# A change to a kernel

A Trainium2 kernel in raw Bass. Each change is traced through the code before it is run; then its result is given, and at the end why.

## The inputs

From the reference program:

~~~python
kernel_name = 'mk_xattn_ffn_d4_seqx_r8_c213b9'
~~~

The reference program's inputs, by name, type and shape:

~~~text
x: float32 [32, 64, 128]
ctx_1024: float32 [32, 64, 128]
_lenS2: int32 [32]
mask_BxS2_bk0: bool [32, 64]
L0_xattn_igate_w: float32 [4, 384]
L0_xattn_igate_b: float32 [4]
L0_xattn_fgate_w: float32 [4, 384]
L0_xattn_fgate_b: float32 [4]
L0_xattn_out_w: float32 [128]
L0_ffn_router_w: float32 [8, 128]
L0_ffn_w1: float32 [8, 256, 128]
L0_ffn_b1: float32 [8, 256]
L0_ffn_w2: float32 [8, 128, 256]
L0_ffn_b2: float32 [8, 128]
L1_xattn_Wq: float32 [128, 1024]
L1_xattn_Wk: float32 [128, 1024]
L1_xattn_Wv: float32 [128, 1024]
L1_xattn_Wo: float32 [1024, 128]
L1_xattn_q_norm_w: float32 [64]
L1_xattn_k_norm_w: float32 [64]
L1_ffn_gate_w: float32 [8, 128]
L1_ffn_up_w: float32 [8, 128, 128]
L1_ffn_up_b: float32 [8, 128]
L1_ffn_down_w: float32 [8, 128, 128]
L1_ffn_down_b: float32 [8, 128]
L1_ffn_sh_up_w: float32 [128, 128]
L1_ffn_sh_up_b: float32 [128]
L1_ffn_sh_down_w: float32 [128, 128]
L1_ffn_sh_down_b: float32 [128]
L2_xattn_sa_wq: float32 [128, 1024]
L2_xattn_sa_wk: float32 [128, 1024]
L2_xattn_sa_wv: float32 [128, 1024]
L2_xattn_sa_wo: float32 [1024, 128]
L2_xattn_sa_bo: float32 [128]
L2_xattn_ca_wq: float32 [128, 1024]
L2_xattn_ca_wk: float32 [128, 1024]
L2_xattn_ca_wv: float32 [128, 1024]
L2_xattn_ca_wo: float32 [1024, 128]
L2_xattn_ca_bo: float32 [128]
L2_xattn_ln1_g: float32 [128]
L2_xattn_ln1_b: float32 [128]
L2_xattn_ln2_g: float32 [128]
L2_xattn_ln2_b: float32 [128]
L2_xattn_ln3_g: float32 [128]
L2_xattn_ln3_b: float32 [128]
L2_xattn_fc1_w: float32 [128, 512]
L2_xattn_fc1_b: float32 [512]
L2_xattn_fc2_w: float32 [512, 128]
L2_xattn_fc2_b: float32 [128]
L2_ffn_ternary_weight: int32 [128, 128]
L2_ffn_bias: float32 [128]
L2_ffn_act_scale: float32 []
L3_xattn_Wq: float32 [128, 128]
L3_xattn_bq: float32 [128]
L3_xattn_Wk: float32 [128, 128]
L3_xattn_bk: float32 [128]
L3_xattn_Wv: float32 [128, 128]
L3_xattn_bv: float32 [128]
L3_xattn_Wo: float32 [128, 128]
L3_xattn_bo: float32 [128]
L3_ffn_W_in: float32 [128, 512]
L3_ffn_b_in: float32 [512]
L3_ffn_W_out: float32 [512, 128]
L3_ffn_b_out: float32 [128]
~~~

## The kernel

This version passes the check below. Parts that the changes do not touch are left out, as marked.

~~~python
from contextlib import ExitStack
import concourse.bass as bass
from concourse import mybir
F32 = mybir.dt.float32
I32 = mybir.dt.int32
U32 = mybir.dt.uint32
U8 = mybir.dt.uint8
ALU = mybir.AluOpType
ACT = mybir.ActivationFunctionType
AX = mybir.AxisListType.X
ABSMAX = bass.bass_isa.ReduceOp.absmax
P = 128
B, S, D = 32, 64, 128
T = B * S
TILES = T // P
PAIRS = TILES // 2
PT = 2 * P
# ... lines 18 to 35 left out
class Stage:
    def __init__(self, index, units, before, sems, reps=PAIRS, ring=6):
# ... lines 38 to 42 left out
        self.per = {e: sum(1 for _, k in units if k == e) for e in "av"}
        self.ring = ring
    def bank(self, name):
        return self.names.index(name) % self.ring
    def filled(self, p, name):
        return p * len(self.units) + (self.filled0 + self.names.index(name) + 1)
# ... lines 49 to 54 left out
    def emptied_before(self, p, name):
        return self._emptied(p, self.names.index(name), 1)
# ... lines 57 to 62 left out
def build_program(nc, wpack, x_in, ctx_in, ctxT_in, rows_in, moeb_in, lens_in, mask_in, tern_in, scale_in, out,
                  layers=8):
    es = ExitStack()
    with es:
        def sb(name, shape, dt=F32):
            return es.enter_context(nc.sbuf_tensor(name, shape, dt))
# ... lines 69 to 71 left out
        wcol, at = {}, 0
        for name, n in SECTIONS:
            wcol[name] = (at, n)
            at += n
        def w(name):
            a, n = wcol[name]
            return W[:, a:a + n]
        x_all = sb("x_all", [P, TILES, D])
        xT_all = sb("xT_all", [P, T])
        ctxT_all = sb("ctxT_all", [P, T])
        tok_all = sb("tok_all", [P, TILES, D])
        neg_len = sb("neg_len", [P, T])
        neg_mask = sb("neg_mask", [P, T])
        rows = sb("rows", [P, len(ROWS), D])
        moeb = sb("moeb", [9, 2, D])
        ternw = sb("ternw", [P, D])
# ... lines 88 to 90 left out
        xn = sb("xn", [P, 2, D])
        xr = sb("xr", [P, 2, D])
# ... lines 93 to 98 left out
        work = sb("work", [P, 12288])
        small = sb("small", [P, 512])
        iota8 = sb("iota8", [P, 16])
        ix = sb("ix", [P, 2, 8], U32)
        row1 = sb("row1", [P, 1])
        row2 = sb("row2", [P, 1])
        row1h = sb("row1h", [P, 4])
        negrow2 = sb("negrow2", [P, 4])
# ... lines 107 to 112 stand in the diff
        iseq = sb("iseq", [P, S])
        lensf = sb("lensf", [P, B])
        actscale = sb("actscale", [P, 2])
        amax = sb("amax", [P, 16])
        warm = sb("warm", [P, 2])
        big = es.enter_context(nc.psum_tensor("banks", [P, 8, 512], F32))
        def bank(i):
            return big[:, i, :]
# ... lines 121 to 124 left out
        tern_i = work[:, 10304:10304 + D].bitcast(I32)
        def row(name, n=2):
            i = ROWS.index(name)
            return rows[:, i:i + 1, :].to_broadcast([P, n, D])
# ... lines 129 to 138 left out
        banks_filled = sem("banks_filled")
        act_emptied = sem("act_emptied")
        dve_emptied = sem("dve_emptied")
# ... lines 142 to 152 left out
        sems = {"a": act_emptied, "v": dve_emptied}
        stages = []
        def stage(units, reps=PAIRS):
            s = Stage(len(stages), units, stages[-1] if stages else None, sems, reps)
            stages.append(s)
            return s
        def pipelined(these, mixing, inputs, late, tail=[]):
            s = stage([])
            s.pro = stage(inputs + late, 1)
            s.body = stage(these + inputs + mixing + late + tail, PAIRS - 1)
            s.epi = stage(these + mixing + tail, 1)
            return s
        first = stage([("none", "a")])
        first.units = []
        first.per = {"a": 0, "v": 0}
        lstm = stage([])
        lstm_units = [("gates", "a"), ("argD", "v"), ("maxD", "a"), ("qk", "v"), ("num", "a")]
        lstm.pro = stage([("gates", "a")], 1)
        lstm.body = stage(lstm_units, PAIRS - 1)
        lstm.epi = stage([u for u in lstm_units if u[0] != "gates"], 1)
# ... lines 173 to 186 left out
        moe0 = stage(moe_units(8, 4, 2))
        scores4 = [(f"s{u}{half}", "v") for u in range(2) for half in range(2)]
        mixing8 = [(f"{k}{u}{n}", "a") for k in "po" for u in range(2) for n in range(2)]
        values4 = [(f"v{c}", "a") for c in range(4)]
        att1 = pipelined(scores4, mixing8, [(f"tok{u}{c}", "a") for u in range(2) for c in range(4)],
                         values4 + [(f"turn{u}{c}", "av"[c % 2]) for u in range(2) for c in range(4)])
        moe1 = stage(moe_units(5, 5, 2))
        satt = pipelined(scores4, mixing8, [(f"qk{c}", "a") for c in range(8)], values4)
# ... lines 195 to 207 stand in the diff
                8: [hid3, out3]}
        run = [s for k in range(layers + 1) for s in plan[k]]
        weight_group = {lstm: 0, moe0: 1, att1: 2, moe1: 3}
        class Handoff:
            def __init__(self, name, n):
                self.sem, self.n = sem(name), n
            def at(self, p, k):
                return self.sem, p * self.n + k
        main = (st[:], mv[:], var[:], rstd[:])
        inner = (small[:, 0:12].rearrange("p (u n) -> p u n", u=2), small[:, 12:16].rearrange("p (u n) -> p u n", u=2),
                 small[:, 16:18], small[:, 18:20])
# ... lines 219 to 250 left out
        def turn_normed(pe, g):
            pe.wait_ge(xn_ready, g)
            pe.wait_ge(xt_stored, g)
            for u in range(2):
                ins = pe.transpose(xtbank[:, u * P:(u + 1) * P], xn[:, u, :], ident[:])
            ins.then_inc(xt_filled, 1)
        settled = sem("settled")
        def settle(pe):
            pe.sem_inc(settled, 1)
        def store_turned(act, g, p):
            act.wait_ge(xt_filled, g + BUMP)
            act.activation(cols(xT_all, p), xtbank, ACT.Copy).then_inc(xt_stored, 1)
        def g_of(s, p):
            return p + PAIRS * stages_run.index(s)
# ... lines 265 to 267 left out
        def before(eng, p):
            return eng.snap((p + (PAIRS - 1)) & (PAIRS - 1))
# ... lines 270 to 319 left out
        def steps_lstm(eng, part):
            s = lstm
            for ring, this, nxt in ((s.pro, False, True), (s.body, True, True), (s.epi, True, False)):
                if eng is nc.tensor:
                    eng.wait_ge(act_emptied, ring.base["a"])
                    eng.wait_ge(dve_emptied, ring.base["v"])
# ... lines 326 to 331 left out
        def lstm_tensor(pe):
            s = lstm
            gw = w("gates").rearrange("p (k n) -> p k n", k=6)
            def part(ring, i, p, this, nxt, last=True):
                if nxt:
                    pe.wait_ge(xt_stored, g_of(s, p) + 3 - PAIRS)
                    settle(pe)
                    pe.wait_ge(*ring.bank_free(i, "gates"))
                    bk = bank(ring.bank("gates"))
# ... lines 341 to 347 left out
                if this:
                    pe.wait_ge(*h_lstm["operands"].at(p, 1))
                    pe.wait_ge(*h_lstm["rows"].at(p, 1))
# ... lines 351 to 363 left out
                    pe.wait_ge(staged, g_of(s, p) + 1 - PAIRS)
                    settle(pe)
                    pe.wait_ge(*ring.bank_free(i, "qk"))
# ... lines 367 to 373 left out
                if this:
                    pe.wait_ge(*ring.emptied(i, "qk"))
# ... lines 376 to 378 left out
                    bk = bank(ring.bank("num"))
# ... lines 380 to 392 left out
        def lstm_scalar(act):
            s = lstm
            def part(ring, i, p, this, nxt, last=True):
                if nxt:
                    act.wait_ge(banks_filled, ring.filled(i, "gates"))
                    bk = bank(ring.bank("gates"))
                    act.activation(lstm_ig, bk[:, 0:PT], ACT.Identity, bias=w("gate_bias")[:, 0:1])
                    act.activation(lstm_z, bk[:, PT:2 * PT], ACT.Identity,
                                   bias=w("gate_bias")[:, 1:2]).then_inc(act_emptied, 1)
                if this and last:
                    store_turned(act, g_of(s, p - 1), before(act, p - 1 if isinstance(p, int) else p + (PAIRS - 1)))
                if this:
                    act.wait_ge(*ring.emptied(i, "argD"))
                    act.wait_ge(banks_filled, ring.filled(i, "maxD"))
                    m8 = bank(ring.bank("maxD"))[:, 0:PT].rearrange("p (u h r) -> p u h r", u=2, h=4)
                    act.activation(lstm_em.rearrange("p (u h) -> p u h", u=2), m8[:, :, :, 0], ACT.Exp,
                                   scale=-1.0).then_inc(act_emptied, 1)
                    act.activation(lstm_D, lstm_D, ACT.Exp).then_inc(h_lstm["D"].sem, 1)
                if nxt:
                    act.wait_ge(*h_lstm["abs"].at(p + 1, 1))
                    act.activation(lstm_e, lstm_e, ACT.Exp, scale=-1.0)
                    act.drain()
                    act.activation(lstm_e, lstm_e, ACT.Ln, bias=1.0).then_inc(h_lstm["ln"].sem, 1)
                if this:
                    act.wait_ge(banks_filled, ring.filled(i, "num"))
                    act.activation(lstm_h, bank(ring.bank("num"))[:, 0:264].rearrange("p (g e) -> p g e", e=33),
                                   ACT.Copy).then_inc(act_emptied, 1)
                if nxt:
                    act.activation(lstm_v[:, :, :, 0:32], pair(tok_all, p + 1).rearrange("p u (h e) -> p u h e", h=4),
                                   ACT.Copy)
                    act.wait_ge(*h_lstm["scans"].at(p + 1, 1))
                    act.activation(lstm_L, lstm_g, ACT.Identity, scale=row1[:], bias=row2[:])
                    for h in range(2):
                        ins = act.activation(lstm_R[:, h, :], lstm_G, ACT.Identity, scale=negrow2[:, h:h + 1],
                                             bias=row1h[:, h:h + 1])
                    ins.then_inc(h_lstm["operands"].sem, 1)
# ... lines 429 to 433 left out
        def lstm_vector(v):
# ... lines 435 to 439 left out
            def scans(p):
                v.wait_ge(*h_lstm["ln"].at(p, 1))
# ... lines 442 to 455 left out
            def exponent(ring, i):
                v.wait_ge(banks_filled, ring.filled(i, "argD"))
                v.tensor_tensor(lstm_D.rearrange("p (g k) -> p g k", g=8),
                                bank(ring.bank("argD")).rearrange("p (g k) -> p g k", g=8),
                                causal[:, None, :].to_broadcast([P, 8, S]), ALU.add).then_inc(dve_emptied, 1)
            def decayed(ring, i, p):
                v.wait_ge(*h_lstm["D"].at(p, 1))
                v.wait_ge(banks_filled, ring.filled(i, "qk"))
                v.scalar_tensor_tensor(out=lstm_C, in0=bank(ring.bank("qk")), scalar=32.0 ** -0.5, in1=lstm_D,
                                       op0=ALU.mult, op1=ALU.mult).then_inc(dve_emptied, 1)
            def divided(ring, i, p):
                v.wait_ge(*ring.emptied(i, "num"))
                v.scalar_tensor_tensor(out=lstm_hv, in0=lstm_h[:, :, 32], scalar=-1.0, in1=lstm_h[:, :, 32],
                                       op0=ALU.mult, op1=ALU.max)
                v.drain()
                v.tensor_tensor(lstm_hv, lstm_hv, lstm_em, ALU.max)
                v.drain()
                v.tensor_scalar(lstm_hv, lstm_hv, 1e-8, None, ALU.add)
                v.drain()
                v.reciprocal(lstm_hr, lstm_hv)
                v.drain()
                v.tensor_tensor(lstm_n, lstm_h[:, :, 0:32], lstm_hr[:, :, None].to_broadcast([P, 8, 32]), ALU.mult)
                v.drain()
                v.reduce_sum(lstm_hm, lstm_n, AX)
                v.drain()
                v.tensor_scalar(lstm_hm, lstm_hm, 1.0 / 32, None, ALU.mult)
                v.drain()
                v.tensor_tensor(lstm_n, lstm_n, lstm_hm[:, :, None].to_broadcast([P, 8, 32]), ALU.subtract)
                v.drain()
                v.tensor_tensor(lstm_n2, lstm_n, lstm_n, ALU.mult)
                v.drain()
                v.reduce_sum(lstm_hs, lstm_n2, AX)
                v.drain()
                v.tensor_scalar(lstm_hs, lstm_hs, 1.0 / 32, 1e-5, ALU.mult, ALU.add).then_inc(h_lstm["hvar"].sem, 1)
            def scaled(p):
                v.wait_ge(*h_lstm["hroot"].at(p, 1))
# ... lines 492 to 499 left out
            def ending(p):
                v.wait_ge(xt_filled, g_of(s, p) + BUMP)
# ... lines 502 to 533 left out
        def moe(tag, s, pre, experts, chunks, func, layer):
# ... lines 535 to 544 left out
            def tensor(pe):
                pe.wait_ge(weights_in[weight_group[s]], 16)
                with pe.Fori(0, PAIRS) as p:
                    g = g_of(s, p)
                    pe.wait_ge(staged, g + 1 - PAIRS)
                    for n, name in enumerate(s.names):
                        if name == "combT":
                            pe.wait_ge(*comb_ready.at(p, 1))
                        pe.wait_ge(*s.bank_free(p, name))
                        bk = bank(s.bank(name))
# ... lines 555 to 588 left out
            def scalar(act):
                with act.Fori(0, PAIRS) as p:
                    for name in ups:
                        j = int(name[2:])
                        act.wait_ge(banks_filled, s.filled(p, name))
                        for c in range(2 * j, min(2 * j + 2, nch)):
                            ins = act.activation(hT[:, c, :], bank(s.bank(name))[:, (c % 2) * PT:(c % 2 + 1) * PT],
                                                 func, bias=w(pre + "_upb")[:, c:c + 1])
                        ins.then_inc(act_emptied, 1)
                    store_turned(act, g_of(s, p), before(act, p))
            def vector(v):
                def sort(p):
                    v.wait_ge(banks_filled, s.filled(p, "route"))
                    v.tensor_copy(lg, bank(s.bank("route"))[:, 0:16].rearrange("p (u e) -> p u e", u=2)) \
                        .then_inc(dve_emptied, 1)
# ... lines 604 to 613 left out
                def weigh(p):
                    v.wait_ge(*given.at(p, 1))
# ... lines 616 to 641 left out
                def combine(p):
                    v.drain()
                    for name in s.names[1:]:
                        if name.startswith("up"):
                            continue
                        v.wait_ge(banks_filled, s.filled(p, name))
                        if name == "combT":
                            v.tensor_copy(combT[0:experts, :], bank(s.bank(name))[0:experts, 0:PT]) \
                                .then_inc(dve_emptied, 1)
# ... lines 651 to 653 left out
                        bk = bank(s.bank(name)).rearrange("p (u e d) -> p u e d", u=2, e=2)
# ... lines 655 to 657 left out
                        ins.then_inc(dve_emptied, 1)
# ... lines 659 to 670 left out
                def ending(p):
                    v.wait_ge(xt_filled, g_of(s, p) + BUMP)
# ... lines 673 to 693 left out
            def pool(g, p):
                g.wait_ge(*asked.at(p, 1))
# ... lines 696 to 704 left out
        pT = work[:, 8192:10240].rearrange("p (u c t) -> p u c t", u=2, c=8)
        oT = work[:, 10240:12288].rearrange("p (u c t) -> p u c t", u=2, c=8)
        mxs = small[:, 0:32].rearrange("p (u g) -> p u g", u=2)
        rs = small[:, 32:64].rearrange("p (u g) -> p u g", u=2)
        ssq = small[:, 64:128]
        rsq = small[:, 128:192]
        def soft_in(v, s, i, p, u, neg, h):
            every = sm[:, u, :].rearrange("p (g k) -> p g k", k=S)
            if neg is not None:
                for half in range(2):
                    v.wait_ge(banks_filled, s.filled(i, f"s{u}{half}"))
                    v.tensor_tensor(sm[:, u, 512 * half:512 * half + 512].rearrange("p (c k) -> p c k", k=P),
                                    bank(s.bank(f"s{u}{half}")).rearrange("p (c k) -> p c k", k=P),
                                    cols(neg, p)[:, None, u * P:(u + 1) * P].to_broadcast([P, 4, P]), ALU.add) \
                        .then_inc(dve_emptied, 1)
                v.drain()
                v.reduce_max(mxs[:, u, :], every, AX)
                v.drain()
                v.tensor_tensor(every, every, mxs[:, u, :, None].to_broadcast([P, 16, S]), ALU.subtract) \
                    .then_inc(h["arg"].sem, 1)
                return
            for half in range(2):
                v.wait_ge(banks_filled, s.filled(i, f"s{u}{half}"))
                v.reduce_max(mxs[:, u, 8 * half:8 * half + 8],
                             bank(s.bank(f"s{u}{half}")).rearrange("p (g k) -> p g k", k=S), AX)
            v.drain()
            for half in range(2):
                v.tensor_tensor(every[:, 8 * half:8 * half + 8, :],
                                bank(s.bank(f"s{u}{half}")).rearrange("p (g k) -> p g k", k=S),
                                mxs[:, u, 8 * half:8 * half + 8, None].to_broadcast([P, 8, S]), ALU.subtract) \
                    .then_inc(dve_emptied, 1)
            v.drain().then_inc(h["arg"].sem, 1)
        def soft_exp(act, p, u, scale, h):
            act.wait_ge(*h["arg"].at(p, u + 1))
            act.activation(sm[:, u, :], sm[:, u, :], ACT.Exp, scale=scale).then_inc(h["exp"].sem, 1)
        def soft_out(v, p, u, h):
            every = sm[:, u, :].rearrange("p (g k) -> p g k", k=S)
            v.wait_ge(*h["exp"].at(p, u + 1))
            v.reduce_sum(rs[:, u, :], every, AX)
            v.drain()
            v.reciprocal(rs[:, u, :], rs[:, u, :])
# ... lines 746 to 753 stand in the diff
                for c in range(4):
                    ins = pe.transpose(bank(s.bank(name))[:, c * P:(c + 1) * P],
                                       sm[:, u, 512 * half + c * P:512 * half + (c + 1) * P], ident[:])
                ins.then_inc(banks_filled, 1)
        def store_probs(act, s, i, u):
            for half in range(2):
                act.wait_ge(banks_filled, s.filled(i, f"p{u}{half}"))
                act.activation(pT[:, u, 4 * half:4 * half + 4, :].rearrange("p c t -> p (c t)"),
                               bank(s.bank(f"p{u}{half}")), ACT.Copy).then_inc(act_emptied, 1)
        def steps(eng, s, part):
            for ring, this, nxt in ((s.pro, False, True), (s.body, True, True), (s.epi, True, False)):
                if eng is nc.tensor:
                    eng.wait_ge(act_emptied, ring.base["a"])
                    eng.wait_ge(dve_emptied, ring.base["v"])
                if ring is s.body:
# ... lines 769 to 773 left out
        def attention(tag, s, wq, wk, wv, wo, normed, group, neg, end):
            h = {k: Handoff(f"{tag}_{k}", 2) for k in ("arg", "exp", "prob")}
            if normed:
                h["var"] = Handoff(f"{tag}_variances", 1)
                h["root"] = Handoff(f"{tag}_roots", 1)
                h["scaled"] = Handoff(f"{tag}_scaled", 2)
            wq, wk, wv = (w(n).rearrange("p (c f) -> p c f", f=P) for n in (wq, wk, wv))
            wo = w(wo).rearrange("p (c f) -> p c f", f=D)
# ... lines 782 to 788 left out
            def scores(pe, s, i, u):
                for half in range(2):
                    name = f"s{u}{half}"
                    pe.wait_ge(*s.bank_free(i, name))
                    settle(pe)
                    bk = bank(s.bank(name))
                    for c in range(4):
                        hp = 4 * half + c
                        for b in range(2):
                            for par in range(2):
                                r0, t0 = par * S, (2 * u + b) * S
# ... lines 800 to 803 left out
            def project(pe, s, i):
# ... lines 805 to 813 left out
                for c in range(8):
                    wt, src = (wq, xs) if c < 4 else (wk, vsrc)
                    pe.wait_ge(*s.bank_free(i, f"qk{c}"))
# ... lines 817 to 828 left out
            def turn_qk(pe, s, i, p):
                for u in range(2):
                    pe.wait_ge(*h["scaled"].at(p, u + 1))
                    for c in range(4):
                        pe.wait_ge(*s.bank_free(i, f"turn{u}{c}"))
                        for j in range(4):
                            a = (4 * (c % 2) + j) * P
                            ins = pe.transpose(bank(s.bank(f"turn{u}{c}"))[:, j * P:(j + 1) * P],
                                               tok(u, c // 2)[:, a:a + P], ident[:])
                        ins.then_inc(banks_filled, 1)
            def mix(pe, s, i, u):
                pe.wait_ge(*s.emptied(i, f"p{u}1"))
                settle(pe)
                for b in range(2):
                    name = f"o{u}{b}"
                    pe.wait_ge(*s.bank_free(i, name))
                    settle(pe)
                    bk = bank(s.bank(name))
                    for hp in range(8):
                        for par in range(2):
                            ins = pe.matmul(bk[par * S:(par + 1) * S, hp * S:(hp + 1) * S],
                                            vv[b * S:(b + 1) * S, u, (2 * hp + par) * S:(2 * hp + par + 1) * S],
                                            pT[b * S:(b + 1) * S, u, hp, par * S:(par + 1) * S],
                                            start=True, stop=True)
                    ins.then_inc(banks_filled, 1)
            def tensor(pe):
                def result(ring, i):
                    for u in range(2):
                        if i is not None:
                            pe.wait_ge(*ring.emptied(i, f"o{u}1"))
                        for c in range(8):
                            ins = pe.matmul(ybank[:, u, :], oT[:, u, c, :], wo[:, c, :], start=(c == 0),
                                            stop=(c == 7))
                    ins.then_inc(y_filled, 1)
                def part(ring, i, p, this, nxt, last=True):
                    if this:
                        if ring is s.body:
                            pe.wait_ge(*ring.emptied_before(i, "turn12" if normed else "qk7"))
                            if normed:
                                pe.wait_ge(*ring.emptied_before(i, "turn13"))
                        settle(pe)
                        scores(pe, ring, i, 0)
                        scores(pe, ring, i, 1)
                    if nxt:
                        pe.wait_ge(staged, g_of(s, p) + 2 - PAIRS)
                        project(pe, ring, i)
# ... lines 875 to 885 stand in the diff
                        values(pe, ring, i)
                    if nxt and normed:
                        turn_qk(pe, ring, i, p + 1)
                    if this:
                        turn_normed(pe, g_of(s, p))
                    if not nxt:
# ... lines 892 to 894 left out
            def scalar(act):
                def part(ring, i, p, this, nxt, last=True):
                    def projected(name):
# ... lines 898 to 900 left out
                        act.wait_ge(banks_filled, ring.filled(i, name))
                        if normed:
                            u, k, half = int(name[3]), c // 2, 512 * (c % 2)
                            act.activation(tok(u, k)[:, half:half + 512], bank(ring.bank(name)), ACT.Copy)
                            act.activation(squares(u, k)[:, half:half + 512], bank(ring.bank(name)), ACT.Square) \
                                .then_inc(act_emptied, 1)
                        else:
                            dst = (qT if c < 4 else kT)[:, 2 * (c % 4):2 * (c % 4) + 2, :]
                            act.activation(dst.rearrange("p c t -> p (c t)"), bank(ring.bank(name)), ACT.Copy) \
                                .then_inc(act_emptied, 1)
                    names = [n for n in s.pro.names if n.startswith("tok" if normed else "qk")]
                    for name in names[0:1]:
                        projected(name)
                    if this:
                        soft_exp(act, p, 0, scale, h)
                    for name in names[1:4]:
                        projected(name)
                    if this:
                        soft_exp(act, p, 1, scale, h)
                    for name in names[4:]:
                        projected(name)
                    if this:
                        store_probs(act, ring, i, 0)
                        store_probs(act, ring, i, 1)
                    if nxt:
                        if normed:
                            act.wait_ge(*h["var"].at(p + 1, 1))
# ... lines 928 to 930 left out
                    if this:
                        for u in range(2):
                            for b in range(2):
                                act.wait_ge(banks_filled, ring.filled(i, f"o{u}{b}"))
                                act.activation(oT[:, u, :, b * S:(b + 1) * S],
                                               bank(ring.bank(f"o{u}{b}")).rearrange("p (c q) -> p c q", q=S),
                                               ACT.Copy).then_inc(act_emptied, 1)
                    if nxt:
                        if ring is s.pro and tag == "sa":
                            act.wait_ge(xn_ready, g_of(s, 0))
                        for c in range(4):
                            act.wait_ge(banks_filled, ring.filled(i, f"v{c}"))
                            act.activation(vv[:, c // 2, 512 * (c % 2):512 * (c % 2) + 512], bank(ring.bank(f"v{c}")),
                                           ACT.Copy).then_inc(act_emptied, 1)
                    if nxt and normed:
                        for u in range(2):
                            for c in (0, 2):
                                name = f"turn{u}{c}"
                                act.wait_ge(banks_filled, ring.filled(i, name))
                                dst = (qT if c < 2 else kT)[:, 0:4, u * P:(u + 1) * P]
                                act.activation(dst, bank(ring.bank(name)).rearrange("p (c t) -> p c t", t=P),
                                               ACT.Copy, scale=w("a1_norm")[:, c // 2:c // 2 + 1]) \
                                    .then_inc(act_emptied, 1)
# ... lines 954 to 956 left out
            def vector(v):
# ... lines 958 to 965 left out
                def divide(p):
                    v.wait_ge(*h["root"].at(p, 1))
# ... lines 968 to 973 left out
                def turned(ring, i):
                    for u in range(2):
                        for c in (1, 3):
                            name = f"turn{u}{c}"
                            v.wait_ge(banks_filled, ring.filled(i, name))
                            dst = (qT if c < 2 else kT)[:, 4:8, u * P:(u + 1) * P]
                            v.tensor_scalar(dst, bank(ring.bank(name)).rearrange("p (c t) -> p c t", t=P),
                                            w("a1_norm")[:, c // 2:c // 2 + 1], None, ALU.mult) \
                                .then_inc(dve_emptied, 1)
# ... lines 983 to 1013 left out
        def end_residual(bias=None):
# ... lines 1015 to 1020 left out
            def second_part(v, s, p):
                v.wait_ge(xt_filled, g_of(s, p) + BUMP)
                norm_apply(v, xr, xn, root(s, p, 1)).then_inc(xn_ready, 1)
            return first_part, second_part
        def end_decoder(gain, shift, bias):
# ... lines 1026 to 1030 left out
            def second_part(v, s, p):
                v.wait_ge(xt_filled, g_of(s, p) + BUMP)
# ... lines 1033 to 1038 left out
                v.tensor_tensor(pair(tok_all, p), xn[:], row(bias), ALU.add).then_inc(xn_ready, 1)
# ... lines 1040 to 1042 left out
        def ffn_tensor(pe):
            s = ffn2
            pe.wait_ge(xn_ready, g_of(s, 0))
            def up(p):
                pe.wait_ge(staged, g_of(s, p) + 1 - PAIRS)
                up_product(pe, s, p, w("fc1"), xs)
                pe.drain().then_inc(inputs_used, 1)
            def down(p):
                pe.wait_ge(*s.emptied(p, "up1"))
                pe.wait_ge(*y_read.at(p, 1))
# ... lines 1053 to 1076 left out
        def ffn_scalar(act):
            s = ffn2
            def hidden(p):
                for j in range(2):
                    act.wait_ge(banks_filled, s.filled(p, f"up{j}"))
# ... lines 1082 to 1084 left out
                    ins.then_inc(act_emptied, 1)
# ... lines 1086 to 1090 left out
        def ffn_vector(v):
            s = ffn2
            def outer(p):
                v.wait_ge(xt_filled, g_of(s, p) + BUMP)
# ... lines 1095 to 1127 left out
        def tern_tensor(pe):
            s = tern
            pe.wait_ge(converted, 1)
            for p in range(PAIRS):
                pe.wait_ge(*tern_ready.at(p, 1))
# ... lines 1133 to 1140 left out
        def tern_vector(v):
# ... lines 1142 to 1145 left out
            v.reciprocal(actscale[:, 1:2], actscale[:, 0:1])
            def quantised(half):
                v.wait_ge(xt_stored, g_of(s, PAIRS // 2 * (half + 1)) + 1 - PAIRS)
# ... lines 1149 to 1165 left out
            def step(p, half=None):
# ... lines 1167 to 1174 left out
                v.wait_ge(xt_filled, g_of(s, p) + BUMP)
                norm_apply(v, xr, xn, root(s, p, 1)).then_inc(xn_ready, 1)
            v.wait_ge(tern_filled, 1)
            v.drain().then_inc(inputs_used, PAIRS)
            quantised(0)
            v.drain().then_inc(tern_ready.sem, 1)
            step(0, half=1)
            with v.Fori(1, PAIRS) as p:
# ... lines 1183 to 1193 stand in the diff
        def steps3(eng, part):
            s = att3
            for ring in (s.pro, s.one, s.body, s.epi):
                if eng is nc.tensor:
                    eng.wait_ge(act_emptied, ring.base["a"])
                    eng.wait_ge(dve_emptied, ring.base["v"])
                if ring is s.pro:
                    part(ring, 0, -1, None)
                elif ring is s.one:
                    part(ring, 0, 0, 1)
                elif ring is s.body:
# ... lines 1205 to 1209 left out
        def att3_tensor(pe):
            s = att3
            def heads(ring, i, p, name):
                pe.wait_ge(*h3["values"].at(p, 1))
                settle(pe)
                pe.wait_ge(*ring.bank_free(i, name))
                settle(pe)
# ... lines 1217 to 1225 stand in the diff
                pe.wait_ge(*ring.emptied(i, source))
                settle(pe)
                pe.wait_ge(*ring.bank_free(i, name))
                for u in range(2):
                    ins = pe.transpose(bank(ring.bank(name))[:, u * P:(u + 1) * P], o3[:, u, :], ident[:])
                ins.then_inc(banks_filled, 1)
# ... lines 1232 to 1234 left out
                    ins = pe.matmul(ybank[:, u, :], o3T[:, u * P:(u + 1) * P], w("l3_wo"), start=True, stop=True)
                ins.then_inc(y_filled, 1)
            def part(ring, i, p, turn):
                if ring is not s.pro:
                    for u in range(2):
                        pe.wait_ge(*h3["spread"].at(p, u + 1))
# ... lines 1241 to 1255 stand in the diff
                    pe.wait_ge(*ring.bank_free(i, "qk"))
                    bk = bank(ring.bank("qk"))
                    pe.matmul(bk[:, 0:PT], w("l3_wq"), cols(xT_all, p + 1), start=True, stop=True)
                    pe.matmul(bk[:, PT:2 * PT], w("l3_wk"), cols(ctxT_all, p + 1), start=True, stop=True) \
# ... lines 1260 to 1270 stand in the diff
                settle(pe)
                for c in range(4):
                    for half in range(2):
                        ins = pe.matmul(bank(ring.bank("v"))[half * S:(half + 1) * S, c * D:(c + 1) * D],
                                        cs[:, c * S:(c + 1) * S], w("l3_wv"), start=True, stop=True)
# ... lines 1276 to 1286 stand in the diff
                    settle(pe)
                    heads(ring, i, p, "o_last")
                    heads_turned(ring, i, "oT_last", "o_last")
                    result(ring, i, "oT_last")
# ... lines 1291 to 1358 stand in the diff
        q_ready = Handoff("q_ready", 1) if layers == 8 else None
        hq_ready = Handoff("hq_ready", 1) if layers == 8 else None
        amax_asked = sem("amax_asked")
        amax_given = sem("amax_given")
        LAST = PAIRS * (len(run) - 1)
        def round16(v, ap, src, sc):
# ... lines 1365 to 1367 left out
        def hid3_tensor(pe):
            s = hid3
            turn_normed(pe, LAST)
# ... lines 1371 to 1375 left out
        def hid3_scalar(act):
            s = hid3
            store_turned(act, LAST, PAIRS - 1)
            with act.Fori(0, PAIRS // 4) as quad:
                for k in range(4):
                    p = quad * 4 + k
                    for j in range(2):
                        act.wait_ge(banks_filled, s.filled(p, f"up{j}"))
                        for i in range(2):
                            ins = act.activation(hid[:, 2 * j + i, bass.ds(PT * p, PT)],
                                                 bank(s.bank(f"up{j}"))[:, i * PT:(i + 1) * PT],
                                                 ACT.Gelu, bias=w("l3_inb")[:, 2 * j + i:2 * j + i + 1])
                        ins.then_inc(act_emptied, 1)
        def scales(v, m, sc, inv, top):
            v.tensor_scalar(m, m, 1e-8, None, ALU.max)
            v.drain()
            v.reciprocal(sc, m)
# ... lines 1393 to 1396 left out
        def quantise_weights(v):
            v.wait_ge(weights_in[4], 16)
            wo4 = w("l3_out").rearrange("p (c f) -> p c f", f=D)
# ... lines 1400 to 1424 left out
        def hid3_vector(v):
# ... lines 1426 to 1432 left out
            v.tensor_reduce(amax[:, 0:1], amax[:, 4:6], AX, ALU.max).then_inc(amax_asked, 1)
# ... lines 1434 to 1445 left out
            v.tensor_reduce(amax[:, 0:1], small[:, 0:PAIRS], AX, ALU.max).then_inc(amax_asked, 1)
# ... lines 1447 to 1455 left out
        def out3_scalar(act):
            act.wait_ge(hq_scale_known, 1)
            with act.Fori(0, PAIRS // 4) as quad:
                for k in range(4):
                    units = hid[:, :, bass.ds(PT * (quad * 4 + k), PT)]
                    act.activation(units, units, ACT.Copy, scale=amax[:, 2:3]).then_inc(hq_scaled.sem, 1)
        def out3_tensor(pe):
            with pe.Fori(0, PAIRS // 2) as j:
                for k in range(2):
                    pe.wait_ge(*hq_ready.at(2 * j + k, 1))
                    down_product(pe, w("l3_out"), hqs[k], (ybank, xtbank.rearrange("p (u d) -> p u d", u=2))[k])
        def out3_vector(v):
            s = out3
            def rounding(p, k):
                v.wait_ge(*hq_scaled.at(p, 1))
# ... lines 1471 to 1488 left out
        if lstm in run:
            for k, n in (("rows", 1), ("operands", 1), ("scans", 1), ("abs", 1), ("ln", 1), ("D", 1), ("hvar", 1), ("hroot", 1)):
                h_lstm[k] = Handoff("lstm_" + k, n)
            def lstm_pool(g, p):
                g.wait_ge(*h_lstm["hvar"].at(p, 1))
# ... lines 1494 to 1509 left out
        if att3 in run:
# ... lines 1511 to 1683 left out
        def _(v):
            v.memset(parity[:], 0.0)
# ... lines 1686 to 1688 left out
            v.memset(parity[0:S, 0:1], 1.0)
            v.memset(parity[S:P, 1:2], 1.0)
            v.memset(quarter[:], 0.0)
            v.drain()
            for h in range(4):
                v.memset(quarter[32 * h:32 * h + 32, h:h + 1], 1.0)
            v.memset(restart[:, 0:PT:S], 0.0)
            v.memset(restart_neg[:, 0:PT:S], -NEG)
            v.wait_ge(consts_made, 1)
# ... lines 1698 to 1703 stand in the diff
            v.drain().then_inc(dve_emptied, BUMP)
            first_vector(v)
            v.wait_ge(rest_in, 96)
            v.tensor_scalar(lstm_ow, row("out_w"), 1.0, None, ALU.add)
            masks(v)
            for s in run:
# ... lines 1710 to 1713 left out
        def _(act):
            act.drain().then_inc(xt_stored, 1)
            act.wait_ge(consts_made, 1)
            act.drain().then_inc(act_emptied, BUMP)
            for p in range(PAIRS - 1):
                store_turned(act, p + 1, p)
# ... lines 1720 to 1722 left out
        def _(pe):
            pe.wait_ge(consts_made, 1)
            with pe.Fori(0, PAIRS - 1) as p:
                turn_normed(pe, p + 1)
            for s in run:
                pe.wait_ge(act_emptied, s.base["a"])
                pe.wait_ge(dve_emptied, s.base["v"])
# ... lines 1730 to 1788 left out
~~~

## The check

Each version is built for the chip and then run in the instruction-level simulator with its race detector on. The run must end, and the outputs must be finite and agree with the reference within bounds. A version can fail by a data race, a semaphore race, a deadlock, NaN or inf, wrong values, a read of memory that it has not written, or a refusal by the build. The simulator fills memory that was never written with NaN and refuses most reads of bytes that still belong to an earlier tile.

## Change 1, to the kernel above

~~~diff
--- before.py
+++ after.py
@@ -107,6 +107,7 @@
         quarter = sb("quarter", [P, 4])
         parity = sb("parity", [P, 2])
         headmask = sb("headmask", [P, 16])
+        headmask4 = sb("headmask4", [P, 4])
         causal = sb("causal", [P, S])
         restart = sb("restart", [P, PT])
         restart_neg = sb("restart_neg", [P, PT])
@@ -195,13 +196,13 @@
         catt = pipelined(scores4, mixing8, [(f"qk{c}", "a") for c in range(8)], values4)
         ffn2 = stage([("up0", "a"), ("up1", "a")])
         tern = stage([])
-        turned4 = [("p00", "a"), ("p01", "a"), ("p10", "a"), ("p11", "a")]
         att3 = stage([])
         att3.pro = stage([("qk", "a")], 1)
-        att3.one = stage(scores4 + [("qk", "a"), ("v", "v")] + turned4, 1)
-        att3.body = stage(scores4 + [("qk", "a"), ("o", "a"), ("v", "v"), ("oT", "a")] + turned4, PAIRS - 2)
-        att3.epi = stage(scores4 + [("o", "a"), ("v", "v"), ("oT", "a")] + turned4 + [("o_last", "a"),
-                                                                                  ("oT_last", "a")], 1)
+        att3.one = stage(scores4 + [("qk", "a"), ("p00", "a"), ("p01", "a"), ("v", "v"), ("p10", "a"), ("p11", "a")], 1)
+        att3.body = stage(scores4 + [("o", "v"), ("qk", "a"), ("p00", "a"), ("p01", "a"), ("oT", "a"), ("v", "v"),
+                                   ("p10", "a"), ("p11", "a")], PAIRS - 2)
+        att3.epi = stage(scores4 + [("o", "v"), ("p00", "a"), ("p01", "a"), ("oT", "a"), ("v", "v"), ("p10", "a"),
+                                    ("p11", "a"), ("o_last", "v"), ("oT_last", "a")], 1)
         hid3 = stage([("up0", "a"), ("up1", "a")])
         out3 = stage([])
         plan = {0: [], 1: [lstm], 2: [moe0], 3: [att1], 4: [moe1], 5: [satt, catt, ffn2], 6: [tern], 7: [att3],
@@ -746,8 +747,8 @@
             v.drain()
             v.tensor_tensor(every, every, rs[:, u, :, None].to_broadcast([P, 16, S]), ALU.mult) \
                 .then_inc(h["prob"].sem, 1)
-        def probs_turned(pe, s, i, p, u, h):
-            pe.wait_ge(*h["prob"].at(p, u + 1))
+        def probs_turned(pe, s, i, p, u, ready):
+            pe.wait_ge(*ready.at(p, u + 1))
             for half in range(2):
                 name = f"p{u}{half}"
                 pe.wait_ge(*s.bank_free(i, name))
@@ -875,11 +876,11 @@
                     if this:
                         if not nxt:
                             result(ring, None)
-                        probs_turned(pe, ring, i, p, 0, h)
+                        probs_turned(pe, ring, i, p, 0, h["prob"])
                         if last and nxt:
                             pe.wait_ge(*ring.emptied_before(i, "o11"))
                             result(ring, None)
-                        probs_turned(pe, ring, i, p, 1, h)
+                        probs_turned(pe, ring, i, p, 1, h["prob"])
                         mix(pe, ring, i, 0)
                         mix(pe, ring, i, 1)
                     if nxt:
@@ -1183,11 +1184,13 @@
                 step(p)
         q3 = work[:, 0:256]
         k3 = work[:, 256:512]
-        vx = work[:, 1024:1536].rearrange("p (u b n) -> p u b n", u=2, b=2)
+        vx = work[:, 512:1088].rearrange("p (g n) -> p g n", n=18)
+        vx5 = work[:, 512:1088].rearrange("p (u b c n) -> p u b c n", u=2, b=2, c=8)
+        rs3 = small[:, 32:64].rearrange("p (g a) -> p g a", a=2)
         o3 = work[:, 1536:1792].rearrange("p (u d) -> p u d", u=2)
         o3T = work[:, 1792:2048]
-        kx = work[:, 2048:6144].rearrange("p (u b h k) -> p u b h k", u=2, b=2, h=16)
-        h3 = {k: Handoff(f"l3_{k}", 2) for k in ("arg", "exp", "prob")}
+        kx = work[:, 2048:3072].rearrange("p (c h k) -> p c h k", c=4, h=4)
+        h3 = {k: Handoff(f"l3_{k}", 2) for k in ("arg", "exp")}
         h3["values"] = Handoff("l3_values", 1)
         h3["spread"] = Handoff("l3_spread", 2)
         end3 = end_residual("l3_bout")
@@ -1217,9 +1220,9 @@
                 for u in range(2):
                     for b in range(2):
                         for hp in range(8):
-                            a = u * D + hp * 16
-                            ins = pe.matmul(bank(ring.bank(name))[b * S:(b + 1) * S, a:a + 16],
-                                            pT[:, u, hp, b * S:(b + 1) * S], vx[:, u, b, hp * 16:hp * 16 + 16],
+                            a = (8 * u + hp) * 18
+                            ins = pe.matmul(bank(ring.bank(name))[b * S:(b + 1) * S, a:a + 18],
+                                            pT[:, u, hp, b * S:(b + 1) * S], vx5[:, u, b, hp, :],
                                             start=True, stop=True)
                 ins.then_inc(banks_filled, 1)
             def heads_turned(ring, i, name, source):
@@ -1241,15 +1244,23 @@
                         for half in range(2):
                             pe.wait_ge(*ring.bank_free(i, f"s{u}{half}"))
                             settle(pe)
+                        for g in (0, 2, 1, 3):
                             for b in range(2):
-                                t0 = (2 * u + b) * S
-                                ins = pe.matmul(bank(ring.bank(f"s{u}{half}"))[b * S:(b + 1) * S, :],
-                                                q3[:, t0:t0 + S],
-                                                kx[:, u, b, 8 * half:8 * half + 8, :].rearrange("p h k -> p (h k)"),
+                                c = 2 * u + b
+                                ins = pe.matmul(bank(ring.bank(f"s{u}{g // 2}"))[b * S:(b + 1) * S,
+                                                                               256 * (g % 2):256 * (g % 2) + 256],
+                                                q3[32 * g:32 * g + 32, c * S:(c + 1) * S],
+                                                kx[32 * g:32 * g + 32, c, :, :].rearrange("p h k -> p (h k)"),
                                                 start=True, stop=True)
-                            ins.then_inc(banks_filled, 1)
-                if turn:
-                    turn_normed(pe, g_of(s, p) + (1 - turn))
+                            if g % 2:
+                                ins.then_inc(banks_filled, 1)
+                    if ring is not s.one:
+                        if ring is s.body:
+                            pe.wait_ge(*ring.emptied_before(i, "p11"))
+                            settle(pe)
+                        heads(ring, i, p - 1, "o")
+                if turn == 1:
+                    turn_normed(pe, g_of(s, p))
                 if ring is not s.epi:
                     pe.wait_ge(xt_stored, g_of(s, p) + 3 - PAIRS)
                     settle(pe)
@@ -1260,11 +1271,11 @@
                         .then_inc(banks_filled, 1)
                 if ring is s.pro:
                     return
+                probs_turned(pe, ring, i, p, 0, h3["exp"])
+                if turn == 2:
+                    turn_normed(pe, g_of(s, p) - 1)
                 if ring is not s.one:
-                    if ring is s.body:
-                        pe.wait_ge(*ring.emptied_before(i, "p11"))
-                        settle(pe)
-                    heads(ring, i, p - 1, "o")
+                    heads_turned(ring, i, "oT", "o")
                 pe.wait_ge(staged, g_of(s, p) + 1 - PAIRS)
                 settle(pe)
                 pe.wait_ge(*ring.bank_free(i, "v"))
@@ -1276,11 +1287,8 @@
                 ins.then_inc(banks_filled, 1)
                 pe.drain().then_inc(inputs_used, 1)
                 if ring is not s.one:
-                    heads_turned(ring, i, "oT", "o")
-                probs_turned(pe, ring, i, p, 0, h3)
-                if ring is not s.one:
                     result(ring, i, "oT")
-                probs_turned(pe, ring, i, p, 1, h3)
+                probs_turned(pe, ring, i, p, 1, h3["exp"])
                 if ring is s.epi:
                     turn_normed(pe, g_of(s, p))
                     pe.wait_ge(*ring.emptied(i, "p11"))
@@ -1291,68 +1299,85 @@
             steps3(pe, part)
         def att3_scalar(act):
             s = att3
-            def heads(ring, i, name):
-                act.wait_ge(banks_filled, ring.filled(i, name))
-                act.activation(o3.rearrange("p u d -> p (u d)"), bank(ring.bank(name))[:, 0:PT], ACT.Copy) \
-                    .then_inc(act_emptied, 1)
             def heads_turned(ring, i, name):
                 act.wait_ge(banks_filled, ring.filled(i, name))
                 act.activation(o3T, bank(ring.bank(name))[:, 0:PT], ACT.Identity, bias=w("l3_qkvb")[:, 2:3]) \
                     .then_inc(act_emptied, 1)
+            def queries(ring, i):
+                act.wait_ge(banks_filled, ring.filled(i, "qk"))
+                bk = bank(ring.bank("qk"))
+                act.activation(q3, bk[:, 0:PT], ACT.Identity, bias=w("l3_qkvb")[:, 0:1])
+                act.activation(k3, bk[:, PT:2 * PT], ACT.Identity, bias=w("l3_qkvb")[:, 1:2]) \
+                    .then_inc(act_emptied, 1)
             def part(ring, i, p, turn):
+                if ring is s.pro:
+                    queries(ring, i)
+                    return
+                if turn == 1:
+                    store_turned(act, g_of(s, p), before(act, p))
+                soft_exp(act, p, 0, 8.0 ** -0.5, h3)
                 if ring is not s.epi:
-                    act.wait_ge(banks_filled, ring.filled(i, "qk"))
-                    bk = bank(ring.bank("qk"))
-                    act.activation(q3, bk[:, 0:PT], ACT.Identity, bias=w("l3_qkvb")[:, 0:1])
-                    act.activation(k3, bk[:, PT:2 * PT], ACT.Identity, bias=w("l3_qkvb")[:, 1:2]) \
-                        .then_inc(act_emptied, 1)
-                if ring is s.pro:
-                    return
-                if turn:
-                    store_turned(act, g_of(s, p) + (1 - turn), before(act, p) if turn == 1 else p - 2)
-                soft_exp(act, p, 0, 8.0 ** -0.5, h3)
+                    queries(ring, i)
                 soft_exp(act, p, 1, 8.0 ** -0.5, h3)
+                for half in range(2):
+                    act.wait_ge(banks_filled, ring.filled(i, f"p0{half}"))
+                    act.activation(pT[:, 0, 4 * half:4 * half + 4, :].rearrange("p c t -> p (c t)"),
+                                   bank(ring.bank(f"p0{half}")), ACT.Copy).then_inc(act_emptied, 1)
+                if turn == 2:
+                    store_turned(act, g_of(s, p) - 1, p - 2)
                 if ring is not s.one:
-                    heads(ring, i, "o")
                     heads_turned(ring, i, "oT")
-                store_probs(act, ring, i, 0)
-                store_probs(act, ring, i, 1)
+                for half in range(2):
+                    act.wait_ge(banks_filled, ring.filled(i, f"p1{half}"))
+                    act.activation(pT[:, 1, 4 * half:4 * half + 4, :].rearrange("p c t -> p (c t)"),
+                                   bank(ring.bank(f"p1{half}")), ACT.Copy).then_inc(act_emptied, 1)
                 if ring is s.epi:
                     store_turned(act, g_of(s, p), p - 1)
-                    heads(ring, i, "o_last")
                     heads_turned(ring, i, "oT_last")
             steps3(act, part)
         def att3_pool(g, ring, i):
             g.wait_ge(*ring.emptied(i, "qk"))
             for u in range(2):
-                for b in range(2):
-                    t0 = (2 * u + b) * S
-                    ins = g.tensor_tensor(kx[:, u, b, :, :], k3[:, None, t0:t0 + S].to_broadcast([P, 16, S]),
-                                          headmask[:, :, None].to_broadcast([P, 16, S]), ALU.mult)
-                ins.then_inc(h3["spread"].sem, 1)
+                g.tensor_tensor(kx[:, 2 * u:2 * u + 2, :, :],
+                                k3[:, u * P:(u + 1) * P].rearrange("p (b k) -> p b k", b=2)[:, :, None, :]
+                                .to_broadcast([P, 2, 4, S]),
+                                headmask4[:, None, :, None].to_broadcast([P, 2, 4, S]), ALU.mult) \
+                    .then_inc(h3["spread"].sem, 1)
         def att3_vector(v):
             s = att3
+            def divided(ring, i, name):
+                v.wait_ge(banks_filled, ring.filled(i, name))
+                heads = bank(ring.bank(name))[:, 0:288].rearrange("p (g n) -> p g n", n=18)
+                v.reciprocal(rs3, heads[:, :, 16:18])
+                v.drain()
+                v.tensor_tensor(o3.rearrange("p u (c a e) -> p (u c) a e", a=2, e=8),
+                                heads[:, :, 0:16].rearrange("p g (a e) -> p g a e", a=2),
+                                rs3[:, :, :, None].to_broadcast([P, 16, 2, 8]), ALU.mult).then_inc(dve_emptied, 1)
             def part(ring, i, p, turn):
                 if ring is s.pro:
+                    v.tensor_copy(vx[:, :, 16:18], parity[:, None, :].to_broadcast([P, 32, 2]))
                     return
                 v.drain()
                 soft_in(v, ring, i, p, 0, None, h3)
+                if turn == 2:
+                    end3[1](v, s, p - 2)
                 soft_in(v, ring, i, p, 1, None, h3)
-                soft_out(v, p, 0, h3)
-                soft_out(v, p, 1, h3)
+                if ring is not s.one:
+                    divided(ring, i, "o")
                 v.wait_ge(banks_filled, ring.filled(i, "v"))
-                v.tensor_tensor(vx.rearrange("p u b (c a e) -> p (u b c) a e", c=8, a=2),
+                v.tensor_tensor(vx[:, :, 0:16].rearrange("p g (a e) -> p g a e", a=2),
                                 bank(ring.bank("v")).rearrange("p (g a e) -> p g a e", a=2, e=8),
                                 parity[:, None, :, None].to_broadcast([P, 32, 2, 8]), ALU.mult) \
                     .then_inc(dve_emptied, 1)
                 v.drain().then_inc(h3["values"].sem, 1)
                 if ring is not s.one:
                     end3[0](v, s, p - 1)
+                if ring is s.epi:
                     end3[1](v, s, p - 1)
+                    divided(ring, i, "o_last")
+                    end3[0](v, s, p)
+                    end3[1](v, s, p)
             steps3(v, part)
-            v.drain()
-            end3[0](v, s, PAIRS - 1)
-            end3[1](v, s, PAIRS - 1)
         hid = work[:, 0:4 * T].rearrange("p (c t) -> p c t", c=4)
         hqs = [work[:, 4 * T + 1024 * k:4 * T + 1024 * k + 4 * PT].rearrange("p (c t) -> p c t", c=4) for k in range(2)]
         wsc = w("m0_up")[:, 0:1536]
@@ -1698,6 +1723,7 @@
             v.reduce_sum(row1[:], ident[:, 0:P:32], AX)
             v.reduce_sum(row2[:], ident[:, 1:P:32], AX)
             v.tensor_copy(row1h[:], ident[:, 0:P:32])
+            v.reduce_sum(headmask4[:], headmask[:].rearrange("p (g j) -> p j g", j=4), AX)
             v.tensor_scalar(negrow2[:], ident[:, 1:P:32], -1.0, None, ALU.mult)
             v.drain().then_inc(xt_filled, BUMP)
             v.drain().then_inc(y_read.sem, 1)
~~~

### Trace

1. Hunks in order.
- `headmask4` [P,4] is added in SBUF.
- The att3 unit lists are reordered; "o" and "o_last" are now emptied by DVE.
- `probs_turned` takes a Handoff, and the attention callers pass `h["prob"]`.
- Layouts: `vx`/`vx5` at work[512:1088], `rs3` at small[32:64], `kx` at work[2048:3072]. `h3["prob"]` is gone.
- `heads` matmuls are 18 columns wide.
- Scores become K=32 matmuls on partitions 32g, in order g = 0,2,1,3. heads "o" moves right after them.
- On PE, `probs_turned` waits on `h3["exp"]`, and the turn and oT steps move.
- On ACT, `queries` moves between the two `soft_exp` calls; `heads` is removed.
- On Pool, `kx` is built from `headmask4`.
- On DVE, `divided` is new, parity is copied into `vx[:, :, 16:18]`, `soft_out` is removed, and `end3[1]` is delayed.
- In setup, `headmask4` is reduced from `headmask`.

2. Shapes and values. `vx` is 32×18 = 576 = 1088−512 columns. In `heads`, the last offset is a = 15·18 = 270, ending at 288 ≤ 512. `kx` is 4·4·64 = 1024 columns. With `headmask[p,h]` set for h = p//8, the sum over g of column 4g+j is 1 for j = (p//8)%4. So matmul g gives heads 4g..4g+3 in bank g//2 at column 256·(g%2), which matches the old order. The rows of pT are (parity, key), so columns 16:18 give the exp sum per head. `divided` multiplies 16×2×8 values by `rs3` [P,16,2]. One PSUM tensor input per DVE instruction is legal. Shapes and algebra agree.

3. Banks, index % 6, body: s00 0, s01 1, s10 2, s11 3, o 4, qk 5, p00 0, p01 1, oT 2, v 3, p10 4, p11 5. PE fills in the order scores, o, qk, p00, p01, oT, v, p10, p11, as listed. For u=0, g=1 increments after bank 0 is complete (g=0 and g=1), and g=3 after bank 1. That gives two increments per u, as before. ACT empties qk, p00, p01, oT, p10, p11 in list order. DVE empties the four s units, then o, then v, also in list order. The `one` and `epi` lists match in the same way.

4. Row tiles sharing a bank. For u=0, the sequence of (g,b), rows, bank, partitions is:
- (0,0): rows 0–31, bank 0, partitions 0–63, columns 0:256.
- (0,1): rows 0–31, bank 0, partitions 64–127.
- (2,0) and (2,1): rows 64–95, bank 1.
- (1,0): rows 32–63, bank 0, partitions 0–63, columns 256:512.
- (1,1): rows 32–63, bank 0, partitions 64–127.
- (3,0) and (3,1): rows 96–127, bank 1, columns 256:512.

Matmuls (0,0) and (1,0) are different row tiles writing the same bank × quadrants. So are (0,1) with (1,1), (2,0) with (3,0), and (2,1) with (3,1).

5. Does anything separate them? Both `bank_free` waits and both `settle(pe)` calls sit in the `for half` loop, ahead of all eight matmuls. Inside `for g in (0, 2, 1, 3)` there is no wait, drain or `settle`. The Trainium skill, "PSUM — Partial Sum Buffer", states that different row tiles cannot access one bank at the same time, that software must synchronise them, and that such writes into one bank × quadrant raise a collision. The Trainium skill, "TensorE: Matmul & The Clock Gate", states that matmuls start and end in order, but those on distinct row groups run concurrently, a few ns apart. A 256-column matmul lasts over 100 ns, so start and end order do not keep (1,0) clear of (0,0). The three matmuls between them are no semaphore.

The kept code separates such pairs. In `mix`, b selects rows `b * S` and each b has its own bank `o{u}{b}`. The old att3 scores used all 128 rows. The new loop does not have a bank for each row tile. This conflict occurs in ring `one` at p=0, u=0, on every schedule.

6. Accumulation bits. Every score matmul has `start=True, stop=True`. Matmul (1,0) clears the bits of bank 0 but not the data of (0,0), and nothing accumulates. Values would survive if the writes were ordered.

7. `q3` and `kx` reuse. ACT's `queries` overwrites `q3`/`k3` after `banks_filled` reaches filled("qk"). The qk matmuls are issued after all score matmuls, and matmuls complete in order. Pool rewrites `kx` after `emptied(i, "qk")`, which follows the same chain. PE reads both after `h3["spread"].at(p, u + 1)`. Pool still increments twice per pair. Closed.

8. Removed `soft_out`. It carried the `h["exp"]` wait, which PE now holds itself, so the transposes read `sm[:, u]` after ACT's Exp. DVE's next `soft_in` overwrites `sm[:, u]` after filled("s{u}0") of the next trip. Those matmuls come after the previous trip's transposes on PE, which closes this reuse.

9. `pT`, `vx`, `o3`.
- heads(p−1) waits on `h3["values"].at(p−1, 1)` and, in the body, on `emptied_before(i, "p11")`. For epi, the ring base waits cover it.
- ACT overwrites `pT[:,0]` after filled p00, which follows the o matmuls.
- DVE overwrites `vx` after filled v, which also follows o.
- The parity columns are written in pro and are followed by `v.drain()` and the values increment.
- `divided` writes `o3` after filled o, which follows the previous oT transposes. `heads_turned` waits on `emptied(i, "o")`, now on `dve_emptied`.
- What used work[512:1088] and small[32:64] in the tern stage depends on lines left out.

10. Delayed norm.
- Ring `one` (p=0, turn 1): PE calls `turn_normed(g(0))`.
- Body p=1: no turn. DVE runs `end3[0](0)`.
- Trip p=2 with turn 2: DVE runs `end3[1](0)`, which waits on `xt_filled ≥ g(0)+BUMP` (met in `one`) and raises `xn_ready` to g(1). PE's `turn_normed(g(2)−1)` needs g(1), so it proceeds. ACT stores pair 0.
- `xr` is read by `end3[1](p−2)` before `end3[0](p−1)` in DVE order.
- Epi p=7: `end3[1](5)`, `end3[0](6)`, `end3[1](6)` gives g(7) for PE's final turn. `divided("o_last")` follows, and PE reaches "o_last" after that turn.

No cycle appears. The turn values passed for body and epi are in lines left out.

11. Setup. `reduce_sum(headmask4 …)` comes after `v.wait_ge(consts_made, 1)` and before the drains that release the other engines. The writer of `headmask` is in lines left out. The new tile adds 16 bytes per partition.

12. Weighing. Counts, hand-offs and values close on the printed lines. The one certain fault is in steps 4 and 5: row tiles g=0 and g=1 write bank s00, and g=2 and g=3 write s01, with nothing between them. It is met on the first att3 score pass. The forecast is a PSUM bank conflict reported as a data race.

Verdict before the run: it fails with a data race (chance of passing: 30 in 100).

### Result

The version failed with a data race.

~~~text
PsumBankConflict: PSUM bank conflict (core 0): PE WRITE(banks) and the earlier PE WRITE(banks) both use PSUM bank 0, partitions 0-31, and nothing orders them: the earlier instruction is PE instruction #5705 and engine PE is only synchronized with PE instructions through #5704. PSUM collision: two Tensor Engine matmuls from different row tiles (stationary operands at SBUF partitions 0 and 32, tiling mode 32x64) write the same PSUM bank quadrant (partitions 0-63 and 0-63) without ordering. The PE array runs different row tiles of one tiling mode concurrently; on trn2 this is NRT error 1004 (PSUM_COLLISION) at 4 or more fp32 columns per matmul and silently wrong sums at 1-2 columns.
Prior Instruction I-6727 :  PE Matmult out=[dt.float32@banks_set:[[4096, 64], [1, 256]]] in=[dt.float32@work_set+2048:[[12288, 32], [1, 256]], dt.float32@work_set:[[12288, 32], [1, 64]]] start_tensor_calc=True stop_tensor_calc=True tile_size=(32, 64) tile_position=(0, 0) 
Current Instruction I-6731 :  PE Matmult out=[dt.float32@banks_set+256:[[4096, 64], [1, 256]]] in=[dt.float32@work_set+395264:[[12288, 32], [1, 256]], dt.float32@work_set+393216:[[12288, 32], [1, 64]]] start_tensor_calc=True stop_tensor_calc=True tile_size=(32, 64) tile_position=(32, 0) 
~~~

## Trying a fix

Steps 4 and 5 found it: I-6727 is (0,0) at SBUF partition 0 and I-6731 is (1,0) at partition 32, both in bank 0. One drain before g = 1 must separate these row tiles; it also covers g = 3 after g = 2, for both u.

~~~diff
--- before.py
+++ after.py
@@ -1246,4 +1246,6 @@
                             settle(pe)
                         for g in (0, 2, 1, 3):
+                            if g == 1:
+                                pe.drain()
                             for b in range(2):
                                 c = 2 * u + b
~~~

The drain lets g = 0 and g = 2 finish before g = 1 and g = 3 write the same banks; the two row tiles still able to overlap use different banks. No count, bank or space total changes, and the drain waits only on issued matmuls, so it adds no deadlock. The remaining risk is a fault hidden behind this one, mainly on left-out lines: the tern stage's use of work[512:1088] and the turn values passed by steps3. Chance of passing: 81 in 100.

The patched version passed the check.

The run confirms that ordering the row tiles removes the collision, and it shows no second fault; the patched version was not run on a chip. The patch cures the fault and gives up the overlap of g = 0 and 2 with g = 1 and 3, while the K=32 scores stay. "must separate" is too strong: a bank for each row tile would also do. The forecast named its two left-out risks as open.

## Why change 1 failed

The deciding rule is in the message and in the Trainium skill, "PSUM — Partial Sum Buffer": different row tiles of one tiling mode must not write one bank × quadrant unsynchronised, even at disjoint columns. Before the change, the scores used `q3[:, t0:t0 + S]`, all 128 rows, so there was one row tile.

A chip would be harmed too: the message gives error 1004 at 4 or more fp32 columns per matmul, and these matmuls have 256.

The trace in hindsight. Steps 4 and 5 decided it, and both hold: they listed the reported pair and found no wait between its two matmuls.

Four steps rested on left-out lines. Step 2 guessed `headmask[p,h]` set for h = p//8, step 9 left the tern stage's use of work[512:1088] and small[32:64] open, step 10 left open the turn values of body and epi, and step 11 did not see the writer of `headmask`. The patched version keeps those ranges, the turn code and the reduction of `headmask`, and the simulator found no fault there.

The message does not name the ring; ring `one` at p=0 is likely. The trace named no second fault, and the passing run showed none.

To carry over. When matmuls take their operands from different partition slices, as after a full-height matmul is split, list row tile, bank and output quadrants for each matmul. Check that no two different row tiles of one tiling mode write the same bank × quadrant without a drain, or a semaphore wait on the earlier one's completion, between them; disjoint columns or reordering do not suffice.
